# A change to a kernel

A Trainium2 kernel in raw Bass. Each change is traced through the code before it is run; then its result is given, and at the end why.

## The inputs

From the reference program:

~~~python
kernel_name = 'mk_early_fusion_d1_tok_img768_r4_755968'
~~~

The reference program's inputs, by name, type and shape:

~~~text
x: float32 [32, 64, 64, 3]
txt: float32 [32, 32, 192]
L0_tok_W: float32 [768, 192]
L0_tok_b: float32 [192]
L0_tok_pos_emb: float32 [16, 192]
L0_attn_Wq: float32 [192, 192]
L0_attn_bq: float32 [192]
L0_attn_Wk: float32 [192, 192]
L0_attn_bk: float32 [192]
L0_attn_Wv: float32 [192, 192]
L0_attn_bv: float32 [192]
L0_attn_Wo: float32 [192, 192]
L0_attn_bo: float32 [192]
L0_ffn_gate_w: float32 [8, 192]
L0_ffn_w13: float32 [8, 1024, 192]
L0_ffn_w2: float32 [8, 192, 512]
L0_ffn_norm_w: float32 [8, 192]
~~~

## The kernel

This version passes the check below. Parts that the changes do not touch are left out, as marked.

~~~python
from contextlib import ExitStack
import numpy as np
import concourse.bass as bass
from concourse import mybir
F32 = mybir.dt.float32
F32R = mybir.dt.float32r
BF16 = mybir.dt.bfloat16
U32 = mybir.dt.uint32
ALU = mybir.AluOpType
ACT = mybir.ActivationFunctionType
AX = mybir.AxisListType
P = 128
B, IMG, PATCH, CH = 32, 64, 16, 3
NPATCH = (IMG // PATCH) ** 2
PDIM = PATCH * PATCH * CH
PK = PDIM // P
NTXT = 32
S = NPATCH + NTXT
D = 192
D0, D1 = P, D - P
HEADS, HD = 12, 16
HG = HEADS // 4
NT = B // 2
HALF = 64
N = B * S
E, H = 8, 512
MH = H // P
CAP = -(-5 * 2 * N // (4 * E))
CC, CR = 4, CAP // 4
ROW = D + E + 2
W_COL, ID_COL, RMS_COL = D, D + E, D + E + 1
SPP = E * CAP // P
FAR = 1.0e5
LN_EPS, RMS_EPS = 1e-5, 1e-6
assert CAP == 480 and N == 1536
def shape_constants():
# ... lines 37 to 42 left out
    sin2 = np.stack([-sin, sin], axis=-1).reshape(S, D)
    rope = np.zeros((P, 2, 2, D), np.float32)
    mask = np.zeros((P, S), np.float32)
    causal = np.where(np.tril(np.ones((S, S), bool)), 0.0, -1.0e30).astype(np.float32)
    for lo in (0, HALF):
        for j, scale in ((0, HD ** -0.5), (1, 1.0)):
            rope[lo:lo + S, 0, j] = cos2 * scale
            rope[lo:lo + S, 1, j] = sin2 * scale
        mask[lo:lo + S] = causal
    c["rope"] = rope.reshape(P, -1)
    c["mask"] = np.tile(mask, (1, HEADS))
    live = np.zeros(P, bool)
    live[:S] = live[HALF:HALF + S] = True
    experts = np.tile(np.arange(E, dtype=np.float32), (P, 1))
# ... lines 57 to 59 left out
        ids[0:S, t] = (2 * t) * S + np.arange(S)
        ids[HALF:HALF + S, t] = (2 * t + 1) * S + np.arange(S)
    power = np.full((P, NT), -0.5, np.float32)
    power = np.concatenate([power, np.full((P, 2), RMS_EPS / 4, np.float32)], axis=1)
    spare = (N + np.arange(E * CAP) % CAP).reshape(P, SPP).astype(np.float32)
    c["small"] = np.concatenate([experts, gap, power, ids, spare], axis=1)
    before = (np.arange(P)[:, None] < np.arange(P)[None, :]) & live[:, None]
    every = np.repeat(live[:, None], P, axis=1)
    c["order"] = np.concatenate([before, every], axis=1).astype(np.float32)
    c["ident"] = np.eye(P, dtype=np.float32)
    return c
EXP0, GAP0, POW0 = 0, E, E + 1
EPS0 = POW0 + NT
IDS0 = EPS0 + 2
SPARE0 = IDS0 + NT
SMALL = SPARE0 + SPP
PEEL = 6
STAT_TILES = [(0, 1), (1, 4), (4, 8), (8, 12), (12, 16)]
STEPS = {"C": 1, "R1": 2, "R2": 8}
def build(nc, patches, txt, posb, tokb, tokw, wqkv, wo, gate, w13, w2, normw,
          rope, mask, small, order, ident, out):
    slots = nc.dram_tensor("slots", (E * CAP, ROW), F32, kind="Internal").ap()
    fused = nc.dram_tensor("patch_tokens", (3 * P, D), F32, kind="Internal").ap()
    with ExitStack() as ctx:
        def sb(name, shape, dt=F32):
            return ctx.enter_context(nc.sbuf_tensor(name, shape, dt))
        def sem(name):
            return ctx.enter_context(nc.semaphore(name))
        idle_sb = sb("idle_sb", [P, 512], BF16)
        ident_sb = sb("ident_sb", [P, P])
        rope_sb = sb("rope_sb", [P, 2, 2 * D])
        mask_sb = sb("mask_sb", [P, HEADS, S])
        small_sb = sb("small_sb", [P, SMALL])
        orderf_sb = sb("orderf_sb", [P, 2 * P])
        order_sb = sb("order_sb", [P, 2 * P], BF16)
        tokw_sb = sb("tokw_sb", [P, PK, D])
        patch_sb = sb("patch_sb", [P, PK, B * NPATCH])
        posb_sb = sb("posb_sb", [P, D])
        tokb_sb = sb("tokb_sb", [P, D])
        ptok_sb = sb("ptok_sb", [P, 4, D])
        wqkv0_sb = sb("wqkv0_sb", [P, 3 * D])
        wqkv1_sb = sb("wqkv1_sb", [D1 + 1, 3 * D])
        wo0_sb = sb("wo0_sb", [P, D])
        wo1_sb = sb("wo1_sb", [D1 + 1, D])
        gate_sb = sb("gate_sb", [P, 2, E])
        zero_sb = sb("zero_sb", [P, SPP, ROW])
        h_all = sb("h_all", [P, NT, D])
        stats = sb("stats", [P, NT, 6])
# ... lines 108 to 162 left out
        w2_sb = sb("w2_sb", [P, 2, MH, D])
        nw0_sb = sb("nw0_sb", [P, E])
        nw1_sb = sb("nw1_sb", [P, E])
        zs = sb("zs", [CR, 2, CC, ROW])
        zn0 = sb("zn0", [CR, CC, D0])
        zn1 = sb("zn1", [CR, CC, 2, D1])
        z0h = sb("z0h", [P, 2, CAP], F32R)
        z0l = sb("z0l", [P, 2, CAP], F32R)
        z1 = sb("z1", [P, 2, CAP], F32R)
        sg = sb("sg", [P, 2, CAP])
        hT = sb("hT", [P, MH, CAP])
        yx = sb("yx", [CR, CC, D])
        yw = sb("yw", [CR, CC, D])
        tok = sb("tok", [CR, E, CC], U32)
        bank = [ctx.enter_context(nc.psum_tensor(f"bank{i}", [P, 512], F32)) for i in range(8)]
        s_patch = sem("patch_in"); s_tokw = sem("tokw_in"); s_posb = sem("posb_in")
        s_const = sem("const_in"); s_wqkv = sem("wqkv_in"); s_wo = sem("wo_in")
        s_txt = sem("txt_in"); s_small = sem("small_in")
        s_patch_rest = sem("other_patches_in"); s_ptok_in = [sem("patch_tokens_placed_tile0"), sem("patch_tokens_placed_tiles1to3")]
        s_fused = sem("other_patch_tokens_out"); s_fused_in = sem("other_patch_tokens_placed"); s_h_out = sem("h_out")
        s_zero = sem("zero_ready"); s_gaps = sem("gaps_ready"); s_ones = sem("ones_ready")
        s_pe_tok = sem("patch_product"); s_posum = sem("pos_bias_sum"); s_ptok = sem("patch_tokens_ready")
        s_order = sem("order_bf16"); s_stat = sem("stats_ready"); s_rstd1 = sem("rstd1_ready")
        s_idle = sem("idle_operand_ready"); s_pre = sem("vector_pre_step"); s_stats = sem("statistics1"); s_zeroed = sem("rows_zeroed")
        s_xn = sem("xn_ready"); s_xt = sem("xn_turned"); s_xT = sem("xT_ready")
        s_qkv = sem("qk_product"); s_vp = sem("v_product"); s_rope = sem("rope_parts"); s_qk = sem("qk_ready")
        s_v = sem("v_ready"); s_qkt = sem("qk_turned"); s_qkT = sem("qkT_ready")
        sA = sem("vector_step_A")
        s_sc = sem("scores"); s_sh = sem("scores_shifted"); s_exp = sem("exp_ready")
        s_pt = sem("probs_turned"); s_pT = sem("pT_ready"); s_mx = sem("maximum_ready")
        s_scread = sem("scores_read")
        s_pv = sem("values_product"); s_att = sem("attention_ready"); s_ot = sem("attention_turned")
        s_oT = sem("oT_ready"); s_proj = sem("projection"); s_var2 = sem("variance2_ready")
        s_rstd2 = sem("rstd2_ready"); s_x2 = sem("x2_ready"); sC = sem("vector_step_C")
        s_res = sem("residual_added"); s_st2 = sem("statistics2"); s_mv2 = sem("mean_variance2")
# ... lines 198 to 201 left out
        s_hots = sem("hots_ready"); s_pos = sem("positions"); s_slot = sem("slot_ready")
        s_disp = sem("slots_written"); sR1 = sem("vector_step_R1")
        sR2 = sem("vector_step_R2"); s_rowx = sem("row_x_ready")
        s_raw = sem("w13_in"); s_w2 = [sem("w2_in_even"), sem("w2_in_odd")]; s_nw = sem("norm_w_in")
# ... lines 206 to 212 left out
        def pipeline(eng, iteration):
            def stages(i):
                return ([0 <= i - k < NT for k in range(5)]
                        + [i % 2 == 1 and 5 <= i <= NT + 3, i % 2 == 0 and 6 <= i <= NT + 4])
            for i in range(PEEL):
                iteration(i, i // 2, i, i % 4, *stages(i))
            with eng.Fori(PEEL // 4, NT // 4 - 1) as turn:
                for k in range(PEEL, PEEL + 4):
                    iteration(turn * 4 + (k - 4), turn * 2 + (k // 2 - 2), PEEL, k % 4, *stages(k))
            for i in range(NT - 2, NT + 5):
                iteration(i, i // 2, i, i % 4, *stages(i))
        @block.sync
        def _(sp):
            sp.dma_start(tokw_sb[:, :, :], tokw).then_inc(s_tokw, 16)
            sp.dma_start(patch_sb[:, :, 0:P], patches[:, :, 0:P]).then_inc(s_patch, 16)
            sp.dma_start(posb_sb[:, :], posb).then_inc(s_posb, 16)
            sp.dma_start(tokb_sb[:, :], tokb).then_inc(s_posb, 16)
            sp.dma_start(small_sb[:, :], small).then_inc(s_small, 16)
            sp.dma_start(patch_sb[:, :, P:4 * P], patches[:, :, P:4 * P]).then_inc(s_patch_rest, 16)
            sp.dma_start(ident_sb[:, :], ident).then_inc(s_const, 16)
            sp.dma_start(wqkv0_sb[:, :], wqkv[0:P, :]).then_inc(s_wqkv, 16)
            sp.dma_start(wqkv1_sb[:, :], wqkv[P:D + 1, :]).then_inc(s_wqkv, 16)
            sp.wait_ge(s_gaps, 2)
            tx = txt.rearrange("(t two) s d -> two s t d", two=2)
            for two in range(2):
                at = two * HALF + NPATCH
                sp.dma_start(h_all[at:at + NTXT, :, :], tx[two]).then_inc(s_txt, 16)
            sp.dma_start(rope_sb[:, :, :], rope.rearrange("p (a b) -> p a b", a=2)).then_inc(s_const, 16)
            sp.dma_start(mask_sb[:, :, :], mask.rearrange("p (a b) -> p a b", a=HEADS)).then_inc(s_const, 16)
            sp.dma_start(orderf_sb[:, :], order).then_inc(s_const, 16)
            sp.dma_start(wo0_sb[:, :], wo[0:P, :]).then_inc(s_wo, 16)
            sp.dma_start(wo1_sb[:, :], wo[P:D + 1, :]).then_inc(s_wo, 16)
            sp.dma_start(gate_sb[:, 0, :], gate[0:P, :]).then_inc(s_wo, 16)
            sp.dma_start(gate_sb[0:D1, 1, :], gate[P:D, :]).then_inc(s_wo, 16)
            sp.wait_ge(s_ptok, 4)
            sp.dma_start(fused.rearrange("(g p) d -> p g d", p=P), ptok_sb[:, 1:4, :]).then_inc(s_fused, 16)
            sp.wait_ge(s_fused, 16)
            fu = fused.rearrange("(t two s) d -> two s t d", two=2, s=NPATCH)
            for two in range(2):
                sp.dma_start(h_all[two * HALF:two * HALF + NPATCH, 4:NT, :], fu[two]).then_inc(s_fused_in, 16)
            sp.wait_ge(s_zero, 1)
            sp.dma_start(out[N:N + CAP, :].rearrange("(c p) d -> p c d", p=CR),
                         zero_sb[0:CR, 0:CC, 0:D]).then_inc(s_h_out, 16)
            sp.dma_start(nw0_sb[:, :], normw[0:P, :]).then_inc(s_nw, 16)
            for lo in (0, D1):
                sp.dma_start(nw1_sb[lo:lo + D1, :], normw[P:D, :]).then_inc(s_nw, 16)
            def load_w13(e):
                sp.dma_start(rawa_sb[:, :], w13[bass.ds(e * D, P), :]).then_inc(s_raw, 16)
                for lo in (0, D1):
                    sp.dma_start(rawb_sb[lo:lo + D1, :], w13[bass.ds(e * D + P, D1), :]).then_inc(s_raw, 16)
            def load_w2(e, par):
                sp.dma_start(w2_sb[:, par, :, :],
                             w2[bass.ds(e * H, H), :].rearrange("(m p) d -> p m d", p=P)).then_inc(s_w2[par], 16)
            def load_slots(e, par):
                sp.dma_start(zs[:, par, :, :],
                             slots[bass.ds(e * CAP, CAP), :].rearrange("(c p) r -> p c r", p=CR)).then_inc(s_zs[par], 16)
            load_w13(0)
            load_w2(0, 0)
            load_w2(1, 1)
            ho = out[0:N, :].rearrange("(b s) d -> b s d", s=S).rearrange("(t two) s d -> two s t d", two=2)
            def residual(tiles):
                sp.wait_ge(s_x2, tiles.stop)
                for two in range(2):
                    sp.dma_start(ho[two, :, tiles], h_all[two * HALF:two * HALF + S, tiles, :]).then_inc(s_h_out, 16)
            residual(slice(0, NT - 4))
            sp.wait_ge(s_disp, 32 * NT + 16)
            load_slots(0, 0)
            load_slots(1, 1)
# ... lines 281 to 285 left out
                    e = pair * 2
                    sp.wait_ge(s_wl, 2 * (e + par))
                    load_w13(e + par)
                    sp.wait_ge(s_down, 2 * (e + (par - 1)))
                    load_w2(e + par, par)
                    sp.wait_ge(s_yw, CC * (e + (par - 1)))
                    sp.wait_ge(s_tok, e + (par - 1))
                    load_slots(e + par, par)
        @block.tensor
        def _(pe):
            def stay_warm(n):
                for _ in range(n):
                    pe.matmul(bank[0][:, :], idle_sb[:, 0:P], idle_sb[:, :], start=True, stop=True)
            pe.wait_ge(s_idle, 1)
            stay_warm(11)
            pe.wait_ge(s_tokw, 16)
            pe.wait_ge(s_patch, 16)
            for g in range(4):
                if g == 1:
                    pe.wait_ge(s_patch_rest, 16)
                for k in range(PK):
                    mm = pe.matmul(bank[g][:, 0:D], patch_sb[:, k, g * P:(g + 1) * P], tokw_sb[:, k, :],
                                   start=(k == 0), stop=(k == PK - 1))
                mm.then_inc(s_pe_tok, 1)
            pe.wait_ge(s_const, 16 * 4)
            pe.wait_ge(s_wqkv, 32)
            pe.wait_ge(s_wo, 64)
            pe.wait_ge(s_ones, 1)
            pe.wait_ge(s_ptok, 4)
            def iteration(i, half, i0, quad, a, b, c, d, m, r1, r2):
                par = quad % 2
                if a:
                    pe.wait_ge(s_xn, i + 1)
                    if i0 >= 1:
                        pe.wait_ge(s_rope, i)
                    pe.transpose(bank[4][:, 0:P], xn[:, 0:D0], ident_sb[:, :])
                    pe.transpose(bank[4][0:D1, P:2 * P], xn[:, D0:D], ident_sb[:, :]).then_inc(s_xt, 1)
                if c:
                    pe.wait_ge(s_pT, 2 * (i - 1))
                    pe.wait_ge(s_v, 4 * (i - 1))
                    if i0 >= 3:
                        pe.wait_ge(s_res, i - 2)
                    for p in range(HEADS // 2):
                        for two in range(2):
                            lo = two * HALF
                            w = 2 * (HD + 1)
                            mm = pe.matmul(bank[6][lo:lo + HALF, p * w:(p + 1) * w],
                                           pT[:, par, p, lo:lo + HALF],
                                           vbd[:, par, two, p, :, :].rearrange("p a b -> p (a b)"),
                                           start=True, stop=True)
                    mm.then_inc(s_pv, 1)
                if b:
                    pe.wait_ge(s_qkT, 5 * i)
# ... lines 339 to 341 left out
                    for g in range(HG):
                        for two in range(2):
                            lo = two * HALF
                            mm = pe.matmul(bank[g // 2][lo:lo + HALF, (g % 2) * 4 * S:(g % 2 + 1) * 4 * S],
                                           qT[:, q, g, lo:lo + HALF],
                                           kbd[:, q, two, g, :, :].rearrange("p a b -> p (a b)"),
                                           start=True, stop=True)
                    mm.then_inc(s_sc, 1)
                if c:
                    pe.wait_ge(s_att, i - 1)
                    pe.transpose(bank[6][:, 0:P], att[:, 0:D0], ident_sb[:, :])
                    pe.transpose(bank[6][0:D1, P:2 * P], att[:, D0:D], ident_sb[:, :]).then_inc(s_ot, 1)
                if a:
                    pe.wait_ge(s_xT, i + 1)
                    pe.matmul(bank[4][:, 0:2 * D], xT0[:, :], wqkv0_sb[:, 0:2 * D], start=True, stop=False)
                    pe.matmul(bank[4][:, 0:2 * D], xT1[:, :], wqkv1_sb[:, 0:2 * D], start=False, stop=True).then_inc(s_qkv, 1)
                    if i0 >= 1:
                        pe.wait_ge(s_v, 4 * i)
                    pe.matmul(bank[5][:, 0:D], xT0[:, :], wqkv0_sb[:, 2 * D:3 * D], start=True, stop=False)
                    pe.matmul(bank[5][:, 0:D], xT1[:, :], wqkv1_sb[:, 2 * D:3 * D], start=False, stop=True).then_inc(s_vp, 1)
                if c:
                    pe.wait_ge(s_oT, i - 1)
                    pe.matmul(bank[6][:, 0:D], oT0[:, :], wo0_sb[:, :], start=True, stop=False)
                    pe.matmul(bank[6][:, 0:D], oT1[:, :], wo1_sb[:, :], start=False, stop=True).then_inc(s_proj, 1)
                if d:
# ... lines 367 to 369 left out
                    if i0 >= 6 and not par:
                        pe.wait_ge(sR2, STEPS["R2"] * (half - 3) + 2)
                    pe.transpose(bank[7][:, 0:P], x2[:, 1 - par, 0:D0], ident_sb[:, :])
                    pe.transpose(bank[7][0:D1, P:2 * P], x2[:, 1 - par, D0:D], ident_sb[:, :]).then_inc(s_x2t, 1)
                if b:
                    pe.wait_ge(s_exp, i)
                    for p in range(HEADS // 2):
                        mm = pe.transpose(bank[p // 3][:, (p % 3) * P:(p % 3 + 1) * P],
                                          pr[:, 2 * p:2 * p + 2, :].rearrange("p a b -> p (a b)"), ident_sb[:, :])
                        if p % 3 == 2:
                            mm.then_inc(s_pt, 1)
                if a:
                    for r in (1, 0):
                        pe.wait_ge(s_qk, 2 * i + 2 - r)
                        for g in range(HG):
                            mm = pe.transpose(bank[2 + r][:, g * P:(g + 1) * P],
                                              qk[:, r, 4 * g:4 * g + 4, :].rearrange("p a b -> p (a b)"), ident_sb[:, :])
                        mm.then_inc(s_qkt, 1)
                if d:
                    pe.wait_ge(s_x2T, i - 2)
                elif r1:
                    pe.wait_ge(s_lg, i - 3)
                if r1:
                    pe.wait_ge(s_hots, half - 1)
                    p0 = 2 * P
                    pe.matmul(bank[7][:, p0:p0 + E], order_sb[:, 0:P], hots[:, 0, :], start=True, stop=True)
                    pe.matmul(bank[7][:, p0 + E:p0 + 2 * E], order_sb[:, 0:P], hots[:, 1, :], start=True, stop=False)
                    pe.matmul(bank[7][:, p0 + E:p0 + 2 * E], order_sb[:, P:2 * P], hots[:, 0, :], start=False, stop=True)
                    pe.matmul(bank[7][:, p0 + 2 * E:p0 + 3 * E], order_sb[:, P:2 * P], hots[:, 0, :], start=True, stop=False)
                    pe.matmul(bank[7][:, p0 + 2 * E:p0 + 3 * E], order_sb[:, P:2 * P], hots[:, 1, :],
                              start=False, stop=True).then_inc(s_pos, 1)
                if d:
                    pe.matmul(bank[7][:, 0:E], x2T0[:, :], gate_sb[:, 0, :], start=True, stop=False)
                    pe.matmul(bank[7][:, 0:E], x2T1[:, :], gate_sb[0:D1, 1, :], start=False, stop=True).then_inc(s_gate, 1)
            pipeline(pe, iteration)
            def turn(e, par):
                for n, (zn, wide) in enumerate(((zn0, "c d -> c d"), (zn1, "c a d -> c (a d)"))):
                    pe.wait_ge(s_zn, 2 * e + (n + 1))
                    for c in range(CC):
                        mm = pe.transpose(bank[4 + n][:, c * CR:(c + 1) * CR], zn[:, c].rearrange(wide),
                                          ident_sb[0:CR, 0:CR])
                    mm.then_inc(s_zt, 1)
            def expert(e, e0, par, more):
                pe.wait_ge(s_wl, 2 * (e + 1))
                pe.wait_ge(s_zh, 2 * e + 1)
                for m in range(MH):
# ... lines 416 to 418 left out
                    for r in range(2):
# ... lines 420 to 428 left out
                        pe.matmul(o, wbh[:, par, cols], z1[:, par, :], start=False, stop=False)
                        mm = pe.matmul(o, wbl[:, par, cols], z1[0:D1, par, :], start=False, stop=True)
                    mm.then_inc(s_up, 1)
                if more:
                    turn(e + 1, 1 - par)
                pe.wait_ge(s_w2[par], 8 * (e - par) + 16)
                for c, parts in ((0, (0, 1, 2)), (2, (0, 1, 2)), (0, (3,)), (2, (3,)),
# ... lines 436 to 442 left out
                    for m in parts:
                        mm = pe.matmul(bank[6 + c // 2][0:CR, (c % 2) * D:(c % 2 + 1) * D],
                                       hT[:, m, c * CR:(c + 1) * CR], w2_sb[:, par, m, :],
                                       start=(m == 0), stop=(m == MH - 1))
                    if c % 2 == 1:
                        mm.then_inc(s_down, 1)
            pe.wait_ge(s_slot, NT // 2)
            stay_warm(34)
# ... lines 451 to 459 left out
        def _(act):
            act.wait_ge(s_gaps, 2)
            act.wait_ge(s_ptok, 1)
            for j in range(P // NPATCH):
                at = (j % 2) * HALF
                act.dma_start(h_all[at:at + NPATCH, j // 2, :],
                              ptok_sb[j * NPATCH:(j + 1) * NPATCH, 0, :]).then_inc(s_ptok_in[j > 1], 16)
            act.wait_ge(s_ones, 1)
            def iteration(i, half, i0, quad, a, b, c, d, m, r1, r2):
# ... lines 469 to 504 left out
                if d:
# ... lines 506 to 510 left out
                    if i0 >= 6:
                        act.wait_ge(s_disp, 32 * (i - 6) + 16)
                    act.copy(rows[:, (quad + 1) % 4, 0:D],
                             x2[:, 1 - par, :]).then_inc(s_rowx, 1)
# ... lines 515 to 534 left out
            def prepare(e, e0, par):
                act.wait_ge(s_zt, 2 * e + 1)
                if e0 >= 2:
                    act.wait_ge(s_up, MH * (e - 1))
                act.mul(z0h[:, par, :], bank[4][:, 0:CAP], nw0_sb[:, bass.ds(e, 1)]).then_inc(s_zh, 1)
                act.wait_ge(s_zt, 2 * e + 2)
                act.mul(z1[:, par, :], bank[5][:, 0:CAP], nw1_sb[:, bass.ds(e, 1)]).then_inc(s_zh, 1)
            def split_high(e, e0, par, n):
                if n == 0:
                    act.wait_ge(s_raw, 48 * (e + 1))
                act.copy((wah, wbh)[n][:, par, :], (rawa_sb, rawb_sb)[n][:, :]).then_inc(s_wh, 1)
# ... lines 546 to 569 left out
            expert(E - 2, E - 2, 0, True)
            expert(E - 1, E - 1, 1, False)
        @block.vector
        def _(dve):
            dve.memset(idle_sb[:, :], 0.0).then_inc(s_idle, 1)
            dve.memset(xT1[D1:D1 + 1, :], 1.0)
            dve.memset(oT1[D1:D1 + 1, :], 1.0)
            dve.memset(qk[:, :, :, :], 0.0)
            dve.memset(vbd[:, :, :, :, :, :], 0.0).then_inc(s_pre, 1)
            dve.wait_ge(s_pre, 1)
            dve.memset(vbd[0:HALF, :, :, :, 0, HD:HD + 1], 1.0)
            dve.memset(vbd[HALF:P, :, :, :, 1, HD:HD + 1], 1.0)
            dve.wait_ge(s_posb, 32)
            dve.tensor_tensor(posb_sb[:, :], posb_sb[:, :], tokb_sb[:, :], ALU.add).then_inc(s_posum, 1)
            dve.wait_ge(s_posum, 1)
            def patch_tokens(g):
                dve.wait_ge(s_pe_tok, g + 1)
                dve.tensor_tensor(ptok_sb[:, g, :], bank[g][:, 0:D], posb_sb[:, :], ALU.add).then_inc(s_ptok, 1)
            def statistics(g):
                lo, hi = STAT_TILES[g]
                if g < 2:
                    dve.wait_ge(s_ptok_in[g], 16 * 2 * (hi - lo))
                if g == 2:
                    dve.wait_ge(s_fused_in, 32)
                for t in range(lo, hi):
                    ins = dve.bn_stats(stats[:, t, :], h_all[:, t, :])
                ins.then_inc(s_stats, 1)
                dve.wait_ge(s_stats, 2 * g + 1)
                for t in range(lo, hi):
                    ins = dve.bn_aggr(mv[:, t, :], stats[:, t, :])
                ins.then_inc(s_stats, 1)
                dve.wait_ge(s_stats, 2 * g + 2)
                dve.tensor_scalar(ve1[:, lo:hi], mv[:, lo:hi, 1], LN_EPS, None, ALU.add).then_inc(s_stat, 1)
            patch_tokens(0)
            dve.memset(pr[:, :, :], 0.0)
            dve.memset(count[:, :], 0.0)
            patch_tokens(1)
            dve.memset(kbd[:, :, :, :, :, :], 0.0).then_inc(s_ones, 1)
            dve.wait_ge(s_gaps, 2)
            dve.wait_ge(s_txt, 32)
            statistics(0)
            patch_tokens(2)
            patch_tokens(3)
            dve.wait_ge(s_rstd1, 1)
            def norm1(t, t0):
                if t0 >= 1:
                    dve.wait_ge(s_xt, t)
                dve.tensor_scalar(xn[:, :], h_all[:, bass.ds(t, 1), :].rearrange("p a d -> p (a d)"),
                                  mv[:, bass.ds(t, 1), 0], rstd1[:, bass.ds(t, 1)],
                                  ALU.subtract, ALU.mult).then_inc(s_xn, 1)
            def steps(sem_, name, t):
                k = [0]
                def link(ins, wait=True):
                    k[0] += 1
                    ins.then_inc(sem_, 1)
                    if wait:
                        dve.wait_ge(sem_, STEPS[name] * t + k[0])
                def done():
                    assert k[0] == STEPS[name], (name, k[0])
                return link, done
            norm1(0, 0)
            statistics(1)
            dve.wait_ge(s_const, 16 * 4)
            dve.tensor_copy(order_sb[:, :], orderf_sb[:, :]).then_inc(s_order, 1)
            def iteration(i, half, i0, quad, a, b, c, d, m, r1, r2):
                par = quad % 2
                if m:
                    dve.wait_ge(s_gate, i - 3)
                    dve.tensor_copy(lg[:, :], bank[7][:, 0:E]).then_inc(s_lg, 1)
                if m:
                    q = par
                    dve.wait_ge(s_ones, 1)
                    dve.wait_ge(s_lg, i - 3)
                    dve.max(top[:, q, :], lg[:, :]).then_inc(s_top, 1)
                    dve.wait_ge(s_ones, 1)
                    dve.wait_ge(s_top, i - 3)
                    dve.max_index(choice[:, q, :], top[:, q, :], lg[:, :]).then_inc(s_choice, 1)
                    dve.wait_ge(s_choice, i - 3)
                    dve.tensor_copy(chosen[:, 2 * q:2 * q + 2], choice[:, q, 0:2]).then_inc(s_chosen, 1)
                    if r1:
                        dve.wait_ge(s_chosen, i - 3)
                if r2:
# ... lines 652 to 654 left out
                    link_r2(dve.tensor_tensor(pos[:, :, :], bank[7][:, p0:p0 + 2 * E].rearrange("p (a e) -> p a e", a=2),
                                              count[:, :].unsqueeze(1).to_broadcast([P, 2, E]), ALU.add))
                    link_r2(dve.tensor_tensor(count[:, :], bank[7][:, p0 + 2 * E:p0 + 3 * E], count[:, :], ALU.add),
                            wait=False)
                if c:
# ... lines 660 to 675 left out
                if b:
# ... lines 677 to 679 left out
                    dve.tensor_tensor(sm[:, 0:8 * S], bank[0][:, 0:8 * S],
                                      mask_sb[:, 0:8, :].rearrange("p a b -> p (a b)"), ALU.add)
                    dve.tensor_tensor(sm[:, 8 * S:12 * S], bank[1][:, 0:4 * S],
                                      mask_sb[:, 8:12, :].rearrange("p a b -> p (a b)"), ALU.add).then_inc(s_scread, 1)
                    dve.wait_ge(s_scread, i)
                    sm3 = sm[:, :].rearrange("p (h k) -> p h k", k=S)
# ... lines 686 to 691 left out
                if a:
# ... lines 693 to 695 left out
                    q2 = bank[4][:, 0:2 * D]
                    dve.tensor_tensor(rc[:, :], q2, rope_sb[:, 0, :], ALU.mult)
                    pairs = q2.rearrange("p (n two) -> p n two", two=2)
                    rs2 = rs[:, :].rearrange("p (n two) -> p n two", two=2)
                    sn2 = rope_sb[:, 1, :].rearrange("p (n two) -> p n two", two=2)
                    dve.tensor_tensor(rs2[:, :, 0], pairs[:, :, 1], sn2[:, :, 0], ALU.mult)
                    dve.tensor_tensor(rs2[:, :, 1], pairs[:, :, 0], sn2[:, :, 1], ALU.mult).then_inc(s_rope, 1)
                if r1:
# ... lines 704 to 706 left out
                    link(dve.tensor_tensor(hot[:, :, :, :].rearrange("p a b e -> p (a b) e"), ex,
                                           chosen[:, :].unsqueeze(2).to_broadcast([P, 4, E]), ALU.is_equal))
                    dve.tensor_tensor(hots[:, :, :], hot[:, :, 0, :], hot[:, :, 1, :], ALU.add).then_inc(s_hots, 1)
                    link(dve.tensor_scalar(base[:, :], chosen[:, :], float(CAP), small_sb[:, GAP0:GAP0 + 1],
                                           ALU.mult, ALU.add), wait=False)
                    done()
                if a and i0 + 1 < NT:
# ... lines 714 to 718 left out
                if r2:
# ... lines 720 to 723 left out
                    dve.wait_ge(s_ratio, half - 2)
                    link(dve.tensor_scalar(total[:, :], ratio[:, :], 1.0, None, ALU.add))
                    link(dve.tensor_reduce(pk[:, :], posk[:, :, :, :].rearrange("p a b e -> p (a b) e"), AX.X, ALU.add),
                         wait=False)
                    link(dve.reciprocal(wts[:, :, 0], total[:, :]))
                    link(dve.tensor_tensor(base[:, :], base[:, :], pk[:, :], ALU.add), wait=False)
                    dve.tensor_tensor(wts[:, :, 1], wts[:, :, 0], ratio[:, :], ALU.mult)
                    link(dve.tensor_scalar(over[:, :], pk[:, :], float(CAP), FAR, ALU.is_ge, ALU.mult))
                    dve.tensor_tensor(slot[:, quad // 2, :],
                                      over[:, :], base[:, :], ALU.add)
                    link(dve.tensor_tensor(wk[:, :, :, :], hot[:, :, :, :],
                                           wts[:, :, :].unsqueeze(3).to_broadcast([P, 2, 2, E]), ALU.mult))
                    dve.tensor_tensor(rows[:, (quad + 2) % 4:(quad + 2) % 4 + 2, W_COL:W_COL + E], wk[:, :, 0, :], wk[:, :, 1, :],
                                      ALU.add).then_inc(s_slot, 1)
                    done()
                if c:
                    dve.wait_ge(s_proj, i - 1)
                    ht = h_all[:, bass.ds(i - 2, 1), :].rearrange("p a d -> p (a d)")
                    dve.tensor_tensor(ht, bank[6][:, 0:D], ht, ALU.add).then_inc(s_res, 1)
                    dve.wait_ge(s_ones, 1)
                    dve.wait_ge(s_res, i - 1)
                    dve.bn_stats(st2[:, :], ht).then_inc(s_st2, 1)
                    dve.wait_ge(s_ones, 1)
                    dve.wait_ge(s_st2, i - 1)
                    dve.bn_aggr(mv2[:, :], st2[:, :]).then_inc(s_mv2, 1)
                    dve.wait_ge(s_mv2, i - 1)
                    if i0 >= 3:
                        dve.wait_ge(s_rstd2, i - 2)
                    dve.tensor_scalar(ve2[:, :], mv2[:, 1:2], LN_EPS, None, ALU.add).then_inc(s_var2, 1)
                    done()
                if i0 < 3:
                    statistics(2 + i0)
            pipeline(dve, iteration)
            def scale(e, e0, par):
                dve.wait_ge(s_zs[par], 8 * (e - par) + 16)
                if e0 >= 1:
                    dve.wait_ge(s_zt, 2 * e)
                dve.tensor_copy(tok[:, bass.ds(e, 1), :], zs[:, par:par + 1, :, ID_COL]).then_inc(s_tok, 1)
                rms = zs[:, par, :, RMS_COL:RMS_COL + 1]
                dve.tensor_tensor(zn0[:, :, :], zs[:, par, :, 0:D0], rms.to_broadcast([CR, CC, D0]),
                                  ALU.mult).then_inc(s_zn, 1)
                dve.tensor_tensor(zn1[:, :, :, :], zs[:, par, :, D0:D].unsqueeze(2).to_broadcast([CR, CC, 2, D1]),
                                  rms.unsqueeze(3).to_broadcast([CR, CC, 2, D1]), ALU.mult).then_inc(s_zn, 1)
            def split_rest(par, e, n):
                dve.wait_ge(s_wh, 2 * e + (n + 1))
                if n == 0:
                    dve.tensor_tensor(wal[:, par, :], rawa_sb[:, :], wah[:, par, :].bitcast(F32), ALU.subtract).then_inc(s_wl, 1)
                else:
                    dve.tensor_tensor(wbl[:, par, :], rawb_sb[0:D1, :], wbh[0:D1, par, :].bitcast(F32),
                                      ALU.subtract).then_inc(s_wl, 1)
            def z_rest(e, par):
                dve.wait_ge(s_zh, 2 * e + 1)
                dve.scalar_tensor_tensor(z0l[:, par, :], bank[4][:, 0:CAP], nw0_sb[:, bass.ds(e, 1)],
                                         z0h[:, par, :].bitcast(F32), ALU.mult, ALU.subtract).then_inc(s_z, 1)
                dve.wait_ge(s_zh, 2 * e + 2)
                low = z1[D1:P, par, :]
                dve.scalar_tensor_tensor(low, bank[5][D1:P, 0:CAP], nw1_sb[D1:P, bass.ds(e, 1)],
                                         low.bitcast(F32), ALU.mult, ALU.subtract).then_inc(s_z, 1)
            def expert(e, e0, par, more):
# ... lines 783 to 794 left out
                for r in range(2):
# ... lines 796 to 798 left out
                    dve.tensor_tensor(yx[:, 2 * r:2 * r + 2, :],
                                      bank[6 + r][0:CR, 0:2 * D].rearrange("p (a d) -> p a d", a=2),
                                      zs[:, par, 2 * r:2 * r + 2, 0:D], ALU.add).then_inc(s_yx, 1)
            for n in range(2):
                split_rest(0, 0, n)
# ... lines 804 to 811 left out
            expert(E - 1, E - 1, 1, False)
        @block.gpsimd
        def _(pool):
            pool.memset(h_all[32:64, :, :], 0.0).then_inc(s_gaps, 1)
            pool.memset(h_all[96:P, :, :], 0.0).then_inc(s_gaps, 1)
            pool.wait_ge(s_gaps, 2)
            pool.memset(zero_sb[:, :, :], 0.0).then_inc(s_zeroed, 1)
            def rstd(g):
                pool.wait_ge(s_stat, g + 1)
                lo, hi = STAT_TILES[g]
                pool.tensor_tensor(rstd1[:, lo:hi], ve1[:, lo:hi], small_sb[:, POW0:POW0 + hi - lo],
                                   ALU.pow).then_inc(s_rstd1, 1)
            pool.wait_ge(s_small, 16)
            for g in range(2):
                rstd(g)
            pool.wait_ge(s_zeroed, 1)
            pool.tensor_copy(zero_sb[:, :, ID_COL], small_sb[:, SPARE0:SPARE0 + SPP]).then_inc(s_zero, 1)
            pool.wait_ge(s_zero, 1)
            pool.wait_ge(s_fused_in, 32)
            pool.dma_start(slots.rearrange("(p r) c -> p r c", p=P), zero_sb[:, :, :]).then_inc(s_disp, 16)
            def iteration(i, half, i0, quad, a, b, c, d, m, r1, r2):
                par = quad % 2
                if a:
                    pool.wait_ge(s_rope, i + 1)
                    if i0 >= 1:
                        pool.wait_ge(s_qkt, 2 * i)
                    if i0 == PEEL:
                        pool.wait_ge(s_hots, half - 2)
                        pool.wait_ge(s_rowx, i - 5)
                    for r in (1, 0):
                        pool.tensor_tensor(qk[:, r, :, 0:HD],
                                           rc[:, r * D:(r + 1) * D].rearrange("p (h d) -> p h d", d=HD),
                                           rs[:, r * D:(r + 1) * D].rearrange("p (h d) -> p h d", d=HD),
                                           ALU.add).then_inc(s_qk, 1)
                if i0 < 3:
                    rstd(2 + i0)
                if d:
                    q = 1 - par
                    pool.wait_ge(s_ssq, i - 2)
                    pool.tensor_tensor(ms[:, q:q + 1], ssq[:, q:q + 1], small_sb[:, EPS0:EPS0 + 1],
                                       ALU.add).then_inc(s_ms, 1)
                    pool.wait_ge(s_ms, i - 2)
                    if i0 >= 6:
                        pool.wait_ge(s_disp, 32 * (i - 6) + 16)
                        pool.wait_ge(s_ms, i - 2)
                    r = (quad + 1) % 4
                    pool.tensor_copy(rows[:, r, ID_COL:ID_COL + 1], small_sb[:, bass.ds(i + (IDS0 - 3), 1)])
                    pool.tensor_tensor(rows[:, r, RMS_COL:RMS_COL + 1], ms[:, q:q + 1],
                                       small_sb[:, POW0:POW0 + 1], ALU.pow).then_inc(s_rms, 1)
                if c:
                    pool.wait_ge(s_var2, i - 1)
                    if i0 >= 3:
                        pool.wait_ge(s_x2, i - 2)
                    pool.tensor_tensor(rstd2[:, :], ve2[:, :], small_sb[:, POW0:POW0 + 1],
                                       ALU.pow).then_inc(s_rstd2, 1)
                if i0 == PEEL:
                    pool.wait_ge(s_disp, 16)
                for t, q in ([(i - 6, par)] if i0 >= 6 else []) + ([(i - 5, 1)] if i0 == NT + 4 else []):
                    pool.wait_ge(s_ones, 1)
                    pool.wait_ge(s_slot, half - 2)
                    pool.wait_ge(s_rms, t + 1)
                    pool.wait_ge(s_rowx, t + 1)
                    for k in range(2):
                        pool.indirect_dma_start(
                            out=slots, out_offset=bass.IndirectOffsetOnAxis(
                                ap=slot[:, quad // 2, 2 * q + k:2 * q + k + 1], axis=0),
                            in_=rows[:, (quad + 2 + (q - par)) % 4, :], in_offset=None,
                            bounds_check=E * CAP - 1, oob_is_err=False).then_inc(s_disp, 16)
            pipeline(pool, iteration)
            pool.wait_ge(s_h_out, 80)
            for e in range(E):
# ... lines 883 to 885 left out
                for c in range(CC):
                    pool.wait_ge(s_yw, CC * e + c + 1)
                    pool.indirect_dma_start(
                        out=out, out_offset=bass.IndirectOffsetOnAxis(ap=tok[:, e, c:c + 1], axis=0),
                        in_=yw[:, c, :], in_offset=None,
                        bounds_check=N + CAP - 1, oob_is_err=True, compute_op=ALU.add).then_inc(s_add, 16)
            pool.wait_ge(s_add, 64 * E)
_INS = ["patches", "txt", "posb", "tokb", "tokw", "wqkv", "wo", "gate", "w13", "w2", "normw",
        "rope", "mask", "small", "order", "ident"]
def kernel(x, txt, L0_tok_W, L0_tok_b, L0_tok_pos_emb, L0_attn_Wq, L0_attn_bq, L0_attn_Wk, L0_attn_bk,
           L0_attn_Wv, L0_attn_bv, L0_attn_Wo, L0_attn_bo, L0_ffn_gate_w, L0_ffn_w13, L0_ffn_w2,
# ... lines 897 to 902 left out
    arrays = {
        "patches": flat.transpose(1, 0, 2),
        "txt": a["txt"],
        "posb": np.tile(a["L0_tok_pos_emb"], (P // NPATCH, 1)),
        "tokb": np.tile(a["L0_tok_b"][None, :], (P, 1)),
        "tokw": a["L0_tok_W"].reshape(PK, P, D).transpose(1, 0, 2),
        "wqkv": np.concatenate([
            np.concatenate([a["L0_attn_Wq"], a["L0_attn_Wk"], a["L0_attn_Wv"]], axis=1),
            np.concatenate([a["L0_attn_bq"], a["L0_attn_bk"], a["L0_attn_bv"]])[None, :]], axis=0),
# ... lines 912 to 920 left out
    for name in _INS:
        arr = np.ascontiguousarray(arrays[name])
        feeds[f"in_{name}"] = arr
        args.append(nc.dram_tensor(f"in_{name}", arr.shape, mybir.dt.from_np(arr.dtype), kind="ExternalInput").ap())
    args.append(nc.dram_tensor("out_rows", (N + CAP, D), F32, kind="ExternalOutput").ap())
# ... lines 926 to 929 left out
~~~

## The check

Each version is built for the chip and then run in the instruction-level simulator with its race detector on. The run must end, and the outputs must be finite and agree with the reference within bounds. A version can fail by a data race, a semaphore race, a deadlock, NaN or inf, wrong values, a read of memory that it has not written, or a refusal by the build. The simulator fills memory that was never written with NaN and refuses most reads of bytes that still belong to an earlier tile. The race detector takes semaphore waits and drains, with what follows from them, as order. Queue order serves between TensorE's matmuls and transposes, except in the row-tile case below; on another engine it does not order a compute instruction's write after an earlier compute instruction's read, whatever the distance. It also counts as data races, when nothing orders them, two engines on one PSUM bank and 32-partition quadrant, reads included; two matmuls from different row tiles of one tiling mode into one bank and quadrant; and two Pool instructions in which different Q7 cores both read or both write the same 16 partitions, the cores being counted from each operand's start partition. A wait on an engine's compute instruction covers its earlier compute instructions. Most reads of SBUF or PSUM bytes last written under another tensor's name are refused, padding included.

## Change 1, to the kernel above

~~~diff
--- before.py
+++ after.py
@@ -74,6 +74,7 @@
 SPARE0 = IDS0 + NT
 SMALL = SPARE0 + SPP
 PEEL = 6
+PATCH_BANK = [0, 6, 7, 0]
 STAT_TILES = [(0, 1), (1, 4), (4, 8), (8, 12), (12, 16)]
 STEPS = {"C": 1, "R1": 2, "R2": 8}
 def build(nc, patches, txt, posb, tokb, tokw, wqkv, wo, gate, w13, w2, normw,
@@ -177,7 +178,7 @@
         bank = [ctx.enter_context(nc.psum_tensor(f"bank{i}", [P, 512], F32)) for i in range(8)]
         s_patch = sem("patch_in"); s_tokw = sem("tokw_in"); s_posb = sem("posb_in")
         s_const = sem("const_in"); s_wqkv = sem("wqkv_in"); s_wo = sem("wo_in")
-        s_txt = sem("txt_in"); s_small = sem("small_in")
+        s_txt = sem("txt_in"); s_small = sem("small_in"); s_ident = sem("identity_in"); s_rope_in = sem("rope_in")
         s_patch_rest = sem("other_patches_in"); s_ptok_in = [sem("patch_tokens_placed_tile0"), sem("patch_tokens_placed_tiles1to3")]
         s_fused = sem("other_patch_tokens_out"); s_fused_in = sem("other_patch_tokens_placed"); s_h_out = sem("h_out")
         s_zero = sem("zero_ready"); s_gaps = sem("gaps_ready"); s_ones = sem("ones_ready")
@@ -228,16 +229,16 @@
             sp.dma_start(posb_sb[:, :], posb).then_inc(s_posb, 16)
             sp.dma_start(tokb_sb[:, :], tokb).then_inc(s_posb, 16)
             sp.dma_start(small_sb[:, :], small).then_inc(s_small, 16)
-            sp.dma_start(patch_sb[:, :, P:4 * P], patches[:, :, P:4 * P]).then_inc(s_patch_rest, 16)
-            sp.dma_start(ident_sb[:, :], ident).then_inc(s_const, 16)
-            sp.dma_start(wqkv0_sb[:, :], wqkv[0:P, :]).then_inc(s_wqkv, 16)
-            sp.dma_start(wqkv1_sb[:, :], wqkv[P:D + 1, :]).then_inc(s_wqkv, 16)
             sp.wait_ge(s_gaps, 2)
             tx = txt.rearrange("(t two) s d -> two s t d", two=2)
             for two in range(2):
                 at = two * HALF + NPATCH
                 sp.dma_start(h_all[at:at + NTXT, :, :], tx[two]).then_inc(s_txt, 16)
-            sp.dma_start(rope_sb[:, :, :], rope.rearrange("p (a b) -> p a b", a=2)).then_inc(s_const, 16)
+            sp.dma_start(ident_sb[:, :], ident).then_inc(s_ident, 16)
+            sp.dma_start(wqkv0_sb[:, :], wqkv[0:P, :]).then_inc(s_wqkv, 16)
+            sp.dma_start(wqkv1_sb[:, :], wqkv[P:D + 1, :]).then_inc(s_wqkv, 16)
+            sp.dma_start(rope_sb[:, :, :], rope.rearrange("p (a b) -> p a b", a=2)).then_inc(s_rope_in, 16)
+            sp.dma_start(patch_sb[:, :, P:4 * P], patches[:, :, P:4 * P]).then_inc(s_patch_rest, 16)
             sp.dma_start(mask_sb[:, :, :], mask.rearrange("p (a b) -> p a b", a=HEADS)).then_inc(s_const, 16)
             sp.dma_start(orderf_sb[:, :], order).then_inc(s_const, 16)
             sp.dma_start(wo0_sb[:, :], wo[0:P, :]).then_inc(s_wo, 16)
@@ -300,20 +301,25 @@
             stay_warm(11)
             pe.wait_ge(s_tokw, 16)
             pe.wait_ge(s_patch, 16)
-            for g in range(4):
-                if g == 1:
-                    pe.wait_ge(s_patch_rest, 16)
+            def patch_product(g):
                 for k in range(PK):
-                    mm = pe.matmul(bank[g][:, 0:D], patch_sb[:, k, g * P:(g + 1) * P], tokw_sb[:, k, :],
+                    mm = pe.matmul(bank[PATCH_BANK[g]][:, 0:D], patch_sb[:, k, g * P:(g + 1) * P], tokw_sb[:, k, :],
                                    start=(k == 0), stop=(k == PK - 1))
                 mm.then_inc(s_pe_tok, 1)
-            pe.wait_ge(s_const, 16 * 4)
+            patch_product(0)
+            pe.wait_ge(s_ident, 16)
             pe.wait_ge(s_wqkv, 32)
-            pe.wait_ge(s_wo, 64)
             pe.wait_ge(s_ones, 1)
-            pe.wait_ge(s_ptok, 4)
             def iteration(i, half, i0, quad, a, b, c, d, m, r1, r2):
                 par = quad % 2
+                if i0 == 1:
+                    pe.wait_ge(s_patch_rest, 16)
+                    pe.wait_ge(s_ptok, 1)
+                    for g in range(1, 4):
+                        patch_product(g)
+                    pe.wait_ge(s_ptok, 4)
+                if i0 == 2:
+                    pe.wait_ge(s_wo, 64)
                 if a:
                     pe.wait_ge(s_xn, i + 1)
                     if i0 >= 1:
@@ -390,6 +396,7 @@
                 elif r1:
                     pe.wait_ge(s_lg, i - 3)
                 if r1:
+                    pe.wait_ge(s_order, 1)
                     pe.wait_ge(s_hots, half - 1)
                     p0 = 2 * P
                     pe.matmul(bank[7][:, p0:p0 + E], order_sb[:, 0:P], hots[:, 0, :], start=True, stop=True)
@@ -584,7 +591,7 @@
             dve.wait_ge(s_posum, 1)
             def patch_tokens(g):
                 dve.wait_ge(s_pe_tok, g + 1)
-                dve.tensor_tensor(ptok_sb[:, g, :], bank[g][:, 0:D], posb_sb[:, :], ALU.add).then_inc(s_ptok, 1)
+                dve.tensor_tensor(ptok_sb[:, g, :], bank[PATCH_BANK[g]][:, 0:D], posb_sb[:, :], ALU.add).then_inc(s_ptok, 1)
             def statistics(g):
                 lo, hi = STAT_TILES[g]
                 if g < 2:
@@ -603,13 +610,10 @@
             patch_tokens(0)
             dve.memset(pr[:, :, :], 0.0)
             dve.memset(count[:, :], 0.0)
-            patch_tokens(1)
             dve.memset(kbd[:, :, :, :, :, :], 0.0).then_inc(s_ones, 1)
             dve.wait_ge(s_gaps, 2)
             dve.wait_ge(s_txt, 32)
             statistics(0)
-            patch_tokens(2)
-            patch_tokens(3)
             dve.wait_ge(s_rstd1, 1)
             def norm1(t, t0):
                 if t0 >= 1:
@@ -629,8 +633,7 @@
                 return link, done
             norm1(0, 0)
             statistics(1)
-            dve.wait_ge(s_const, 16 * 4)
-            dve.tensor_copy(order_sb[:, :], orderf_sb[:, :]).then_inc(s_order, 1)
+            dve.wait_ge(s_rope_in, 16)
             def iteration(i, half, i0, quad, a, b, c, d, m, r1, r2):
                 par = quad % 2
                 if m:
@@ -751,8 +754,13 @@
                         dve.wait_ge(s_rstd2, i - 2)
                     dve.tensor_scalar(ve2[:, :], mv2[:, 1:2], LN_EPS, None, ALU.add).then_inc(s_var2, 1)
                     done()
-                if i0 < 3:
-                    statistics(2 + i0)
+                if i0 == 0:
+                    for g in range(1, 4):
+                        patch_tokens(g)
+                    dve.wait_ge(s_const, 16 * 2)
+                    dve.tensor_copy(order_sb[:, :], orderf_sb[:, :]).then_inc(s_order, 1)
+                if 1 <= i0 <= 3:
+                    statistics(1 + i0)
             pipeline(dve, iteration)
             def scale(e, e0, par):
                 dve.wait_ge(s_zs[par], 8 * (e - par) + 16)
@@ -826,9 +834,6 @@
                 rstd(g)
             pool.wait_ge(s_zeroed, 1)
             pool.tensor_copy(zero_sb[:, :, ID_COL], small_sb[:, SPARE0:SPARE0 + SPP]).then_inc(s_zero, 1)
-            pool.wait_ge(s_zero, 1)
-            pool.wait_ge(s_fused_in, 32)
-            pool.dma_start(slots.rearrange("(p r) c -> p r c", p=P), zero_sb[:, :, :]).then_inc(s_disp, 16)
             def iteration(i, half, i0, quad, a, b, c, d, m, r1, r2):
                 par = quad % 2
                 if a:
@@ -843,8 +848,12 @@
                                            rc[:, r * D:(r + 1) * D].rearrange("p (h d) -> p h d", d=HD),
                                            rs[:, r * D:(r + 1) * D].rearrange("p (h d) -> p h d", d=HD),
                                            ALU.add).then_inc(s_qk, 1)
-                if i0 < 3:
-                    rstd(2 + i0)
+                if i0 == 1:
+                    pool.wait_ge(s_zero, 1)
+                    pool.wait_ge(s_fused_in, 32)
+                    pool.dma_start(slots.rearrange("(p r) c -> p r c", p=P), zero_sb[:, :, :]).then_inc(s_disp, 16)
+                if 1 <= i0 <= 3:
+                    rstd(1 + i0)
                 if d:
                     q = 1 - par
                     pool.wait_ge(s_ssq, i - 2)
~~~

### Trace

1. The diff, hunk by hunk.
- `PATCH_BANK = [0, 6, 7, 0]`: patch groups move from banks 0,1,2,3 to 0,6,7,0.
- New semaphores `s_ident` and `s_rope_in`. `s_const` now counts only mask and order (32 at most).
- SP: text, identity, wqkv and rope loads are moved ahead of the remaining patches.
- PE: product 0 comes before the pipeline. Products 1..3 and the `s_ptok` 4 wait move to `i0 == 1`, and `s_wo` 64 to `i0 == 2`. `s_order` is awaited in `r1`.
- DVE: `patch_tokens` 1..3 and the order copy go to the end of iteration 0. `statistics(2..4)` go to the ends of iterations 1..3. `s_rope_in` replaces `s_const`.
- Pool: the zero DMA to `slots` moves into iteration 1, and `rstd(2..4)` into iterations 1..3.

2. Constants first. PE transposes need `ident_sb`: `pe.wait_ge(s_ident, 16)` precedes the pipeline. DVE reads `rope_sb` in iteration 0 under `dve.wait_ge(s_rope_in, 16)`. `mask_sb` is first read in stage b, i=1, after `dve.wait_ge(s_const, 16 * 2)` at the end of iteration 0. `s_const` is fed by exactly two DMAs, so 32 means both have landed; the Trainium skill's DMA page counts a landed DMA as the full 16. No printed wait still asks `s_const` for 64.

3. `wo0_sb` and `wo1_sb` are first used in stage c, i=2; `gate_sb` in stage d, i=3. The `s_wo` 64 wait stands at the top of iteration 2, and four DMAs of 16 feed it. `order_sb` is read in `r1` from i=5, after `s_order` 1. `wqkv` has kept its wait of 32.

4. Does product 3 overwrite bank 0 while DVE still reads product 0? PE waits `s_ptok` 1 before product 1, and that increment sits on DVE's read of bank 0. This closes it. The warm-up matmuls and product 0 share bank 0 on TensorE alone, with full 128-row operands, where queue order serves.

5. Banks 6 and 7 at PE iteration 1: stage c first uses bank 6 at i=2, stage d bank 7 at i=3. Iteration 0 has only stage a (`0 <= i-k < NT` with k=0), which writes banks 4, 5, 2 and 3. While DVE reads bank 6 for group 1, PE writes 7 and then 0, which are different banks. Scores at i=1 write banks 0 and 1 only after `pe.wait_ge(s_ptok, 4)`, so DVE's read of group 3 is finished. No collision.

6. Without the early `s_ptok` 4, does iteration 0 lose an order it needed? Its transposes go into banks 2 and 3 too; these banks no longer hold patch products. `s_ones` 1 covers DVE's memsets of `xT1`, `oT1`, `qk`, `vbd`, `pr`, `count` and `kbd`, all issued before it.

7. A cycle around iteration 0? DVE iteration 0 writes `s_rope` 1 and `norm1(1)`, then waits `s_pe_tok` 2. PE reaches product 1 after its iteration 0, whose last wait is `s_qk` 2. Pool iteration 0 gives these after `s_rope` 1. Pool enters its loop after `rstd(1)`, fed by `statistics(1)`, which DVE issues before the loop and which needs only ACT's placement of group 0. ACT needs `s_ptok` 1 and `s_gaps` 2. PE then passes `s_patch_rest` 16, whose DMA is issued behind only the `s_gaps` wait, and makes products 1..3. DVE gives `s_ptok` 4 and PE goes on. No cycle in printed lines.

8. Fused tokens: SP waits `s_ptok` 4, stores groups 1..3 to `fused`, waits `s_fused` 16 and fills `h_all` tiles 4..15, patch rows. `patch_tokens` write `ptok_sb` groups 1..3 while ACT's DMA reads group 0: disjoint. The DMA writes tiles 4 and up while DVE reads tiles 0..3 for i<3. `statistics(2)` at the end of i=1 waits `s_fused_in` 32, before any read of tile 4. Text and gap rows are on other partitions or ordered by `s_gaps`.

9. Pool iteration 1: both `qk` additions come first, then `s_zero` 1 and `s_fused_in` 32. SP's chain does not need pool iteration 1, so this releases. The zero DMA still raises `s_disp` by 16. The first indirect write is at i=6 behind `s_disp` 16; SP's total remains `32 * NT + 16` = 528. `zero_sb` is complete by `s_zero`.

10. Statistics counts: g=2,3,4 run in order, waiting `s_stats` 5/6, 7/8, 9/10. Pool `rstd(4)` waits `s_stat` 5, given at the end of DVE iteration 3. Does DVE iteration 3 need pool work behind that? `s_qk` is produced before `rstd`. `dve.wait_ge(s_rstd2, i - 2)` = 1 comes from pool iteration 2, whose `rstd(3)` needs only DVE's end of iteration 2. Pool's i=3 stage d feeds `rows`, not DVE iteration 3 in the printed lines. No cycle there.

11. Is the delay too late for the data? `norm1(4)` runs in DVE iteration 3; group 2 is ready from iteration 1. Tile 8 is needed at i=7 and group 3 comes at i=2; tile 12 at i=11, group 4 at i=3. Data order is adequate. The exact `s_rstd1` wait ahead of `norm1` lies in the omitted lines 714 to 718. A count of 3 at i=1, or of 5 at i=3, would now stand ahead of the statistics it needs and hang; nothing printed shows such a count, so it stays a residual risk.

12. `small_sb` on DVE: pool waits `s_small` before `rstd(0)`, and DVE waits `s_rstd1` 1, so the order follows through pool. The operands are of kinds legal for their engines: DVE may read one PSUM input, and pool touches SBUF and DRAM only.

13. Weighing: no printed line leaves an access unordered or closes a cycle. The riskiest new access is product 3 into bank 0, closed before by `s_ptok` 1 and after by `s_ptok` 4. The remaining doubt is the omitted `s_rstd1` counts, where a fault would be a deadlock. The forecast is a pass.

Verdict before the run: it passes the check (chance of passing: 75 in 100).

### Result

The version passed the check. It also gave the right result on a Trainium2 chip.

## Why change 1 passed

A near version deadlocked:

~~~text
DeadlockException: Deadlock detected!
simulate(): machine quiescent with 34 timeline(s) still parked — deadlock:
  core 0 I-1676: parked on SemWait { wait: SyncWait { sync_type: semaphore, id: 137, ant_name: Some("qk_turned"), wait_mode: sem_ge_imm, wait_value: Some(1), wait_reg: None }, receive_overhead_ns: 8 }
  core 0 I-222: parked on SemWait { wait: SyncWait { sync_type: semaphore, id: 135, ant_name: Some("qk_ready"), wait_mode: sem_ge_imm, wait_value: Some(1), wait_reg: None }, receive_overhead_ns: 29 }
[cut]
~~~

From that version to this one:

~~~diff
--- before.py
+++ after.py
@@ -835,7 +835,4 @@
             pool.wait_ge(s_zeroed, 1)
             pool.tensor_copy(zero_sb[:, :, ID_COL], small_sb[:, SPARE0:SPARE0 + SPP]).then_inc(s_zero, 1)
-            pool.wait_ge(s_zero, 1)
-            pool.wait_ge(s_fused_in, 32)
-            pool.dma_start(slots.rearrange("(p r) c -> p r c", p=P), zero_sb[:, :, :]).then_inc(s_disp, 16)
             def iteration(i, half, i0, quad, a, b, c, d, m, r1, r2):
                 par = quad % 2
@@ -852,4 +849,8 @@
                                            rs[:, r * D:(r + 1) * D].rearrange("p (h d) -> p h d", d=HD),
                                            ALU.add).then_inc(s_qk, 1)
+                if i0 == 1:
+                    pool.wait_ge(s_zero, 1)
+                    pool.wait_ge(s_fused_in, 32)
+                    pool.dma_start(slots.rearrange("(p r) c -> p r c", p=P), zero_sb[:, :, :]).then_inc(s_disp, 16)
                 if 1 <= i0 <= 3:
                     rstd(1 + i0)
~~~

The fragile point is where Pool waits for `s_fused_in` 32. Patch products 1..3 now run at the top of PE iteration 1, so this chain passes through iteration 0: SP waits `s_ptok` 4, DVE's `patch_tokens(1..3)` wait `s_pe_tok`, and PE reaches those products only after its iteration 0, whose last waits are `s_qk` 1 and 2. Pool's additions in its own iteration 0 give `s_qk`.

This version puts the wait under `if i0 == 1:`, behind both `qk` additions of iteration 1. Pool has then already given everything PE needs to reach the products. In the near version the same wait and DMA stood before Pool's pipeline, which closes a cycle of PE, DVE, SP and Pool.

The message fits. I-222, parked on "qk_ready" at 1, is likely PE's first `pe.wait_ge(s_qk, 2 * i + 2 - r)`. I-1676, on "qk_turned" at 1, is likely a consumer of the transposes PE never made; its line is left out. Pool's own parked wait is not among the printed entries.

The kernel before the change had the same three Pool lines there safely: PE made all four products before its pipeline. The deciding rule is from the code: engines run in program order, so a wait must not precede the work that releases it.

The trace in hindsight. Steps 7 and 9 together decided it: step 7 walks PE's products back to Pool iteration 0, and step 9 puts the `qk` additions ahead of `s_fused_in` 32. Step 13 named product 3 into bank 0 as the riskiest access; the near run shows the tighter place is Pool's wait.

Step 7 is false in "needs only ACT's placement of group 0": `statistics(1)` also stands behind `s_txt` 32 and, through `norm1(0)`, `s_rstd1` 1. Neither needs iteration 0, so its conclusion holds.

Steps 7 and 11 took the place of the later `norm1` calls from left-out lines, and step 11 left the `s_rstd1` counts there open. The pass settles that doubt in the simulator: no count there hangs; the chip run separately gave the right result.

To carry over. When work is deferred into a pipelined loop, follow each wait fed by it back through every engine, and check that no engine stands at that wait before issuing what the deferred work needs from its first iteration.
